# A change to a kernel

A Trainium2 kernel in raw Bass. Each change is traced through the code before it is run; then its result is given, and at the end why.

## The inputs

From the reference program:

~~~python
kernel_name = 'mk_flamingo_gated_d1_seqx_r2_c312c7'
~~~

The reference program's inputs, by name, type and shape:

~~~text
x: float32 [16, 224, 512]
ctx_1024: float32 [16, 750, 512]
g_xattn: float32 [1]
g_ffn: float32 [1]
L0_xattn_Wq: float32 [512, 512]
L0_xattn_Wk: float32 [512, 512]
L0_xattn_Wv: float32 [512, 512]
L0_xattn_Wo: float32 [512, 512]
L0_ffn_w1: float32 [8, 512, 2048]
L0_ffn_b1: float32 [8, 2048]
L0_ffn_w2: float32 [8, 2048, 512]
L0_ffn_b2: float32 [8, 512]
~~~

## The kernel

This version passes the check below. Parts that the changes do not touch are left out, as marked.

~~~python
from contextlib import ExitStack
import concourse.bass as bass
from concourse import mybir
F32 = mybir.dt.float32
F32R = mybir.dt.float32r
I32 = mybir.dt.int32
ALU = mybir.AluOpType
ACT = mybir.ActivationFunctionType
P = 128
HI, LO = 0, 1
TERMS = ((HI, HI), (HI, LO), (LO, HI))
RSQRT_SEED = float(0x5F3759DF)
EPS = 1e-5
def rsqrt_steps(nc, y, v, tmp, var):
    yield lambda: nc.vector.tensor_scalar(v, var, EPS, None, ALU.add)
    yield lambda: nc.vector.tensor_scalar(y.bitcast(I32), v.bitcast(I32), -0.5, RSQRT_SEED, ALU.mult, ALU.add)
    for _ in range(3):
        yield lambda: nc.vector.scalar_tensor_tensor(out=tmp, in0=y, scalar=-0.5, in1=y, op0=ALU.mult, op1=ALU.mult)
# ... lines 19 to 24 stand in the diff
    S = 3 * io["ctxT"].shape[3] // KT
    HEADS = 4
    HD = P // HEADS
    LT = L // 2
    SC = S // 3
    ST = S // 6
    STEPS = KT * 3
    SCALE = float(HD) ** -0.5
    E, C, _, _ = io["w1"].shape
    FC = 2 * P
# ... lines 35 to 70 stand in the diff
        if known(b, -1):
            return FILL_FIRST
        if known(b, 0):
            return FILL_0
# ... lines 75 to 81 stand in the diff
    def bank_of(b, kind, i):
        if known(b, 0):
# ... lines 84 to 87 left out
    def target(b, kind, i):
        return {"K": b + (i + AHEAD) // STEPS, "V": b + (i < 2), "Q": b + (i < KT), "T": b + 1}.get(kind, b - 1)
# ... lines 90 to 98 stand in the diff
        return (i + AHEAD) % STEPS
    def attends(b):
        return not isinstance(b, int) or 0 <= b < B
    def follows(b):
# ... lines 103 to 108 stand in the diff
        if not isinstance(value, int) or value > 0:
            eng.wait_ge(sem_, value)
    def alone(eng, sem_, value):
        at(eng, sem_, value)
        own(eng)
    def batches(eng, body):
        body(-1, -1, 1)
        body(0, 0, 0)
        body(1, 0, 1)
        for h in range(1, (B - 2) // 2):
            body(2 * h, h, 0)
            body(2 * h + 1, h, 1)
        body(B - 2, (B - 2) // 2, 0)
        body(B - 1, (B - 2) // 2, 1)
        body(B, B // 2, 0)
# ... lines 124 to 129 left out
    with ExitStack() as ctx:
        def sb(name, shape, dt=F32):
            return ctx.enter_context(nc.sbuf_tensor(name, shape, dt))
        def sem(name):
            return ctx.enter_context(nc.semaphore(name))
        scores_ps = ctx.enter_context(nc.psum_tensor("scores_ps", [P, HEADS, 512], F32))
        heads_ps = ctx.enter_context(nc.psum_tensor("heads_ps", [P, 512], F32))
# ... lines 137 to 141 left out
        q_stage = sb("q_stage", [P, 2, 2, L], F32R)
        k_st3 = sb("k_st3", [3 * HD, 3, HEADS, SC], F32R)
        q_st3 = sb("q_st3", [3 * HD, 2, HEADS, L], F32R)
        v_sb = sb("v_sb", [P, 8, D])
# ... lines 146 to 165 stand in the diff
        HALF = (KT // 2) * D
        probs_flat = probs[:].rearrange("p a h l -> p (a h l)")
# ... lines 168 to 186 left out
        xt = w["Q"][:].rearrange("p a t d -> p (a t d)")[:, 0:2 * KT * T].rearrange("p (a t l) -> p a t l", a=2, t=KT)
        xt_raw = [ctx_raw[:, r, 0:2 * T].rearrange("p (t l) -> p t l", t=2) for r in range(2)]
# ... lines 189 to 194 stand in the diff
        hid_ps = [fill_ps[:, 0, :], fill_ps[:, 1, :], fill_ps[:, 2, :], heads_ps[:]]
        def fill_bank(b, kind, i):
# ... lines 197 to 199 left out
        s_w_in = [sem(f"w_in{r}") for r in range(2 * len(w))]
        s_w_hi, s_w_lo = sem("w_hi"), sem("w_lo")
        s_ctx_in = [sem(f"ctx_in{r}") for r in range(2)]
        s_ctx_hi, s_ctx_lo = sem("ctx_hi_s"), sem("ctx_lo_s")
        s_x_in, s_xr_in, s_g_in, s_gate = sem("x_in"), sem("xr_in"), sem("g_in_s"), sem("gate_s")
# ... lines 205 to 217 stand in the diff
        s_k_st = [sem(f"k_stored{r}") for r in range(RING)]
        s_q_st = [sem(f"q_stored{mt}") for mt in range(KT)]
        s_scores, s_probs, s_av = sem("scores_full"), sem("probs_ready"), sem("av_done")
        s_o_hi, s_o_lo = sem("oT_hi"), sem("oT_lo")
        s_stat_st, s_x1T_st = sem("stat_stored"), sem("x1T_stored")
        s_norm_in, s_centred, s_normed = sem("norm_in"), sem("xt_centred"), sem("xt_normed")
        s_ew_in = {(m, r): sem(f"w{m}_in{r}") for m in (1, 2) for r in range(2)}
        s_ew_hi = {m: sem(f"w{m}_hi") for m in (1, 2)}
        s_ew_lo = {m: sem(f"w{m}_lo") for m in (1, 2)}
# ... lines 227 to 237 left out
        def _(sp):
            def load_ctx(n, h, par, c):
                alone(sp, s_ctx_lo, 3 * n + c - 1)
# ... lines 241 to 248 stand in the diff
                alone(sp, s_scores, STEPS * n + j - 2)
                for t, half in enumerate((HI, LO, HI)):
                    sp.dma_start(k_st3[t * HD:(t + 1) * HD, r].bitcast(F32),
                                 scr["k"][j % RING, half].rearrange("(j p) s -> p j s", p=HD)).then_inc(s_k_in[r], 16)
# ... lines 253 to 261 left out
            def body(b, h, par):
                nh, npar = (h, 1) if par == 0 else (h + 1, 0)
                for s in range(STEPS):
# ... lines 265 to 273 left out
                        expert_start()
                    if known(b, B - 1) and s == 5:
# ... lines 276 to 305 stand in the diff
                    alone(sp, s_x1T_st, 16 * NB)
                alone(sp, s_xt_lo, 2 * e)
# ... lines 308 to 314 left out
            def load_norm(e):
                if known(e, 0):
# ... lines 317 to 334 stand in the diff
                    alone(sp, s_av, STEPS * B)
                sp.dma_start(raw_of(e, 1, c), io["w1"][bass.ds(e, 1), c].rearrange("a p f -> p (a f)")
# ... lines 337 to 351 left out
            def expert(e):
                for c in range(C):
# ... lines 354 to 356 left out
                        load_w1(e, c)
# ... lines 358 to 363 stand in the diff
                    if c == 3 and not known(e, E - 1):
                        load_xt(e + 1)
                        load_norm(e + 1)
                    if c == 5:
# ... lines 368 to 371 left out
                        for i in range(NB):
                            sp.dma_start(resT[:, :, i * L:(i + 1) * L],
                                         scr["x1T"][bass.ds(e * NB + i, 1)].rearrange("b p t l -> p (b t) l")
                                         ).then_inc(s_res_in, 16)
# ... lines 376 to 382 stand in the diff
            load_w(4)
# ... lines 384 to 387 left out
            sp.dma_start(g_in[:, 0:1], io["g_xattn"].partition_broadcast(P)).then_inc(s_g_in, 16)
# ... lines 389 to 391 left out
            for dt in range(KT):
                sp.wait_ge(s_out, KT * (E - 1) + dt + 1)
                sp.dma_start(out[E - 1, :, dt, :], outT[:, dt, :]).then_inc(s_last_stored, 16)
            sp.wait_ge(s_last_stored, 16 * KT)
        @block.gpsimd
        def _(pool):
            nc.gpsimd.memset(ident[:], 0.0).then_inc(s_ident, 1)
# ... lines 399 to 404 stand in the diff
                at(pool, s_q_in[mt % 2], 16 * COPIES * (2 * n + mt // 2 - 1))
                own(pool)
                pool.dma_start(scr["q"][mt].rearrange("h p l -> p h l"), q_stage[:, mt % 2].bitcast(F32)
                               ).then_inc(s_q_st[mt], 16)
            def store_k(b, i):
                n, j = target(b, "K", i), step_of(i)
                alone(pool, done["K"], nth("K", b, i))
                at(pool, s_k_in[(j - RING) % 3], 16 * COPIES * (4 * n + (j - RING) // 3 + 1))
                own(pool)
# ... lines 414 to 438 stand in the diff
            for mt in range(KT):
                pool.wait_ge(s_q_st[mt], 16 * B)
            pool.wait_ge(s_stored, 16 * (E - 1))
        @block.tensor
        def _(pe):
            def three_terms(out_, lhsT, rhs, halves=None):
                for kt in range(KT):
                    if halves is not None and kt % (KT // 2) == 0:
                        pe.wait_ge(s_w_lo, halves + 2 * kt // KT + 1)
                    for t, (a, c) in enumerate(TERMS):
                        last = pe.matmul(out_, lhsT(kt, a), rhs(kt, c), start=(kt == 0 and t == 0),
                                         stop=(kt == KT - 1 and t == 2))
                return last
# ... lines 452 to 478 left out
            def heads(b, par, h):
# ... lines 480 to 482 left out
                for mt in (2 * h, 2 * h + 1):
                    cols = slice(mt % 2 * L, (mt % 2 + 1) * L)
                    for pair in range(3):
                        step = 3 * mt + pair
                        pe.wait_ge(s_probs, STEPS * b + step + 1)
                        for t in range(2):
                            for j in range(HEADS):
                                last = pe.matmul(heads_ps[j * HD:(j + 1) * HD, cols],
# ... lines 491 to 493 left out
                        last.then_inc(s_av, 1)
            def fill(b, kind, i):
                bank_free(b, kind, i)
                ps = fill_bank(b, kind, i)
                n = target(b, kind, i)
                if kind == "T":
# ... lines 500 to 506 stand in the diff
                    if mt == 0:
                        pe.wait_ge(s_ctx_lo, 3 * n + c + 1)
                    if known(b, -1) and step_of(i) == 0:
                        first = {"halves": 0}
                    last = three_terms(ps[:, 0:SC], lambda kt, a: w["K"][:, a, kt, mt * P:(mt + 1) * P],
                                       lambda kt, a: ctx_hl[:, c, a, kt, :], **first)
                elif kind == "V":
                    c, r = i % 6 // 2, i % 2
                    first = {}
                    if r == 0:
                        pe.wait_ge(s_ctx_lo, 3 * n + c + 1)
                    if known(b, -1):
                        first = {"halves": 4}
                    last = three_terms(ps[0:ST, :], lambda kt, a: ctx_hl[:, c, a, kt, r * ST:(r + 1) * ST],
                                       lambda kt, a: w["V"][:, a, kt, :], **first)
                elif kind == "Q":
                    if i == 0 and known(b, -1):
                        pe.wait_ge(done["T"], 2)
                    elif i == 0:
                        pe.wait_ge(s_x_lo, n)
                    first = {}
                    if known(b, -1) and i == 0:
# ... lines 529 to 548 stand in the diff
                    if attends(b):
                        scores(b, s)
                    if s == 0 and follows(b):
                        heads(b - 1, 1 - par, 1)
# ... lines 553 to 569 stand in the diff
            def hidden(e, c, k, halves=(0, 1)):
                slot = c % 2
                if 0 not in halves:
                    hidden_half(e, c, k, 1)
                    return
                if k == 0:
                    pe.wait_ge(s_ew_lo[1], C * e + c + 1)
                    if c == 0:
                        pe.wait_ge(s_xt_lo, 2 * (e + 1))
                bank = 2 * (c % 2) + k
                if known(e, 0) and bank == 3 and c == 1:
                    pe.wait_ge(s_o_lo, 2 * B)
                elif known(e, 0) and c < 2:
                    kind, i = [(kind, i) for _, kind, i in fills(B - 1) if bank_of(B - 1, kind, i) == bank][-1]
                    pe.wait_ge(done[kind], nth(kind, B - 1, i))
                at(pe, s_gelu, 2 * (C * e + c - 2) + k + 1)
                for half in halves:
                    hidden_half(e, c, k, half)
            def hidden_half(e, c, k, half):
                slot, bank = c % 2, 2 * (c % 2) + k
                for kt in range(half * KT // 2, (half + 1) * KT // 2):
                    for t, (a, d) in enumerate(TERMS):
                        last = pe.matmul(hid_ps[bank][:, 0:T], w1[:, slot, a, kt, k * P:(k + 1) * P], xt[:, d, kt, :],
                                         start=(kt == 0 and t == 0), stop=(kt == KT - 1 and t == 2))
                if half == 1:
                    last.then_inc(s_hid_full, 1)
            def y(e, c):
                slot = c % 2
                pe.wait_ge(s_ew_lo[2], C * e + c + 1)
                pe.wait_ge(s_h_lo, C * e + c + 1)
                if c == 0:
# ... lines 601 to 608 stand in the diff
                            last = pe.matmul(y_ps[:, dt, 0:T], w2[:, slot, a, k, dt * P:(dt + 1) * P],
                                             hid_hl[:, slot, d, k, :], start=(c == 0 and k == 0 and t == 0),
                                             stop=(c == C - 1 and k == 1 and t == 2))
                    last.then_inc(s_y, 1)
# ... lines 613 to 624 left out
        def _(act):
# ... lines 626 to 647 left out
            def leave(b, kind, i):
# ... lines 649 to 651 left out
                ps = fill_bank(b, kind, i)
                n = target(b, kind, i)
                if kind == "T":
                    nc.scalar.copy(xnT[:, HI, :, i * LT:(i + 1) * LT],
                                   ps[:, 0:KT * LT].rearrange("p (t l) -> p t l", l=LT)).then_inc(hi["T"], 1)
                elif kind == "K":
                    j = step_of(i)
                    at(act, s_k_st[(j - 3) % RING], 16 * (2 * n + (j - 3) // RING + 1))
                    nc.scalar.copy(k_stage[:, j % 3, HI, :], ps[:, 0:SC]).then_inc(hi["K"], 1)
# ... lines 661 to 681 stand in the diff
                nc.scalar.copy(v_sb[0:ST, v_place(1 - par if i < 2 else par, i % 6), :], fill_bank(b, "V", i)[0:ST, :]).then_inc(done["V"], 1)
            def body(b, h, par):
                nh, npar = (h, 1) if par == 0 else (h + 1, 0)
# ... lines 685 to 690 stand in the diff
                        o_hi(b, 0)
                    for kind, i in fills_at(b, s):
                        if kind == "V":
# ... lines 694 to 704 stand in the diff
                            ctx_hi(0, 0, 0, CTX_HI[s])
                        if s == 11:
                            act.wait_ge(s_g_in, 32)
                            nc.scalar.activation(gate[:], g_in[:], ACT.Tanh).then_inc(s_gate, 1)
# ... lines 709 to 721 left out
                        e_hi(0, 2, 0)
# ... lines 723 to 728 stand in the diff
                    act.wait_ge(full["Q"], 4 * B)
                for half in range(2):
                    act.wait_ge(s_normed, 2 * e + half + 1)
                    nc.scalar.copy(xt[:, HI, 2 * half:2 * half + 2, :], xt_raw[half]).then_inc(s_xt_hi, 1)
            def e_hi(e, m, c):
                slot = c % 2
# ... lines 735 to 771 left out
        def _(dve):
            def ctx_lo(n, par, c):
                dve.wait_ge(s_ctx_hi, 3 * n + c + 1)
                nc.vector.tensor_tensor(ctx_chunk(c, LO), ctx_raw[:, chunk_place(par, c)], ctx_chunk(c, HI).bitcast(F32),
                                        ALU.subtract).then_inc(s_ctx_lo, 1)
            def w_lo(n):
                dve.wait_ge(s_w_hi, n + 1)
# ... lines 779 to 824 stand in the diff
                bc = [x_mr[:, m, :].unsqueeze(1).broadcast_to([P, KT, L]) for m in range(2)]
                nc.vector.tensor_tensor(x_t, x_t, bc[0], ALU.subtract).then_inc(s_x_cent, 1)
                dve.wait_ge(s_x_cent, n)
                nc.vector.tensor_tensor(x_t, x_t, bc[1], ALU.mult).then_inc(s_x_norm, 1)
# ... lines 829 to 835 left out
            def leave(b, kind, i):
# ... lines 837 to 848 left out
                elif kind == "Q":
                    nc.vector.tensor_tensor(q_stage[:, i % 2, LO, :], ps[:, 0:L], q_stage[:, i % 2, HI, :].bitcast(F32),
                                            ALU.subtract).then_inc(done["Q"], 1)
                elif kind == "O":
                    dve.wait_ge(full["O"], nth("O", b, i))
                    if i == 0:
# ... lines 855 to 863 stand in the diff
                    if s == 0 and follows(b):
# ... lines 865 to 869 left out
                    if known(b, -1):
                        for n in W_LO.get(s, ()):
                            w_lo(n)
                        if s in CTX_LO:
# ... lines 874 to 891 stand in the diff
                            normalise(0)
# ... lines 893 to 901 left out
                        e_lo(0, 2, 0)
# ... lines 903 to 908 stand in the diff
                    nc.vector.tensor_tensor(xt[:, LO, 2 * half:2 * half + 2, :], xt_raw[half],
                                            xt[:, HI, 2 * half:2 * half + 2, :].bitcast(F32), ALU.subtract
                                            ).then_inc(s_xt_lo, 1)
            def e_lo(e, m, c):
                slot = c % 2
# ... lines 914 to 917 left out
            def split_hidden(e, c):
                slot = c % 2
# ... lines 920 to 954 left out
            def expert(e):
                first = known(e, 0)
# ... lines 957 to 960 left out
                for c in range(2 if first else 0, C):
                    if c + 1 < C:
# ... lines 963 to 968 stand in the diff
                        add_bias(e)
# ... lines 970 to 976 left out
def build(nc, io, out):
    B, L, D = io["x"].shape
    S = 3 * io["ctxT"].shape[3] * 128 // D
    scr = {
# ... lines 981 to 987 stand in the diff
           L0_ffn_w2, L0_ffn_b2):
# ... lines 989 to 992 left out
    E, F = L0_ffn_b1.shape
    D = L0_ffn_b2.shape[1]
    B, S, _ = ctx_1024.shape
# ... lines 996 to 1013 left out
    arrays, io = {}, {}
# ... lines 1015 to 1017 left out
        io[name] = nc.dram_tensor(f"{name}_in", a.shape, mb.dt.from_np(a.dtype), kind="ExternalInput").ap()
# ... lines 1019 to 1023 left out
~~~

## The check

Each version is built for the chip and then run in the instruction-level simulator with its race detector on. The run must end, and the outputs must be finite and agree with the reference within bounds. A version can fail by a data race, a semaphore race, a deadlock, NaN or inf, wrong values, a read of memory that it has not written, or a refusal by the build. The simulator fills memory that was never written with NaN and refuses most reads of bytes that still belong to an earlier tile.

## Change 1, to the kernel above

~~~diff
--- before.py
+++ after.py
@@ -19,6 +19,8 @@
         yield lambda: nc.vector.tensor_tensor(tmp, tmp, v, ALU.mult)
         yield lambda: nc.vector.scalar_tensor_tensor(out=y, in0=tmp, scalar=1.5, in1=y, op0=ALU.add, op1=ALU.mult)
 RSQRT_STEPS = 11
+FOLD_STEPS = 6
+MOMENT_STEPS = 3
 def flamingo_block(nc, io, scr, out):
     B, L, D = io["x"].shape
     KT = D // P
@@ -35,36 +37,39 @@
     T = B * L // E
     NB = T // L
     COPIES = 3
+    TB = 32
+    LB = L // TB
     AHEAD = 6
     RING = 6
     VISIT = STEPS // 2
     assert L == 2 * LT and S == 6 * ST and LT <= P and ST <= P and 2 * L <= 512
     assert T == NB * L and NB == 2 and KT == 4 and T <= 512 and C % 2 == 0 and C >= 4 and E >= 3
-    assert B >= 8 and B % 4 == 0 and STEPS == 12
-    FILL = [(1, "K", 0), (1, "O", 0), (2, "K", 1), (2, "O", 1), (3, "K", 2), (3, "V", 2), (3, "U", 0), (3, "U", 1),
+    assert B >= 8 and B % 4 == 0 and STEPS == 12 and L == TB * LB and 4 * LB <= TB
+    FILL = [(1, "K", 0), (1, "O", 0), (2, "K", 1), (2, "O", 1), (3, "K", 2), (3, "V", 2),
             (4, "K", 3), (4, "V", 3), (5, "V", 4), (5, "V", 5), (6, "K", 4), (7, "K", 5), (7, "K", 6), (7, "Q", 0),
-            (8, "K", 7), (8, "V", 0), (9, "K", 8), (9, "K", 9), (9, "S", 0), (9, "Q", 1), (10, "K", 10), (10, "V", 1),
+            (8, "K", 7), (8, "V", 0), (9, "K", 8), (9, "K", 9), (9, "Q", 1), (10, "K", 10), (10, "V", 1),
             (11, "K", 11), (11, "Q", 2), (11, "Q", 3)]
     FILL_FIRST = [(0, "K", 6), (1, "T", 0), (1, "T", 1), (2, "Q", 0), (3, "Q", 1), (4, "K", 7), (5, "K", 8), (6, "K", 9),
-                  (7, "V", 0), (8, "K", 10), (9, "K", 11), (9, "Q", 2), (9, "Q", 3),
-                  (9, "S", 1)]
+                  (7, "V", 0), (8, "K", 10), (9, "K", 11), (9, "Q", 2), (9, "Q", 3)]
     FILL_0 = [(0, "V", 7), (1, "K", 0), (1, "K", 1), (2, "V", 2), (3, "K", 2), (3, "V", 3), (4, "K", 3),
               (4, "V", 4), (5, "V", 5)] + [f for f in FILL if f[0] > 5]
     FILL_LAST = [(0, "K", 0), (0, "K", 1), (1, "K", 2), (1, "O", 0), (2, "K", 3), (2, "V", 2), (3, "O", 1),
-                 (3, "V", 3), (4, "V", 4), (5, "V", 5), (6, "K", 4), (7, "K", 5), (8, "U", 0), (9, "U", 1), (9, "S", 0)]
+                 (3, "V", 3), (4, "V", 4), (5, "V", 5), (6, "K", 4), (7, "K", 5)]
     K_FIRST = {i: n + 1 for n, i in enumerate(i for _, k, i in FILL_FIRST if k == "K")}
     BANK = {(k, i): g % 3 for g, (_, k, i) in enumerate(FILL)}
     BANK_FIRST = {(k, i): g % 3 for g, (_, k, i) in enumerate(FILL_FIRST)}
     BANK_0 = {(k, i): g % 3 for g, (_, k, i) in enumerate(FILL_0)}
-    BANK_BESIDE = {(k, i): g % 3 for g, (_, k, i) in enumerate(FILL_LAST)} | {("K", 4): 2, ("K", 5): 2, ("S", 0): 2, ("U", 0): 2, ("U", 1): 2}
-    BANK_LAST = {("O", 0): 0, ("O", 1): 1, ("U", 0): 2, ("U", 1): 3, ("S", 0): 0}
+    BANK_BESIDE = {(k, i): g % 3 for g, (_, k, i) in enumerate(FILL_LAST)} | {("K", 4): 2, ("K", 5): 2}
+    BANK_LAST = {("O", 0): 0, ("O", 1): 1}
     W_HI = {3: (4, 5), 5: (6, 7)}
     W_LO = {0: (2,), 1: (3,), 3: (4, 5), 5: (6, 7)}
     TURNS = {("T", 0): 24, ("Q", 0): 15}
     CTX_HI = {1: 2}
     CTX_LO = {1: 1, 2: 2}
     CTX_SPLITS = {5: 0, 6: 1, 7: 2}
-    HIDDEN_AT = {7: [(0, 0, 0)], 8: [(0, 0, 1)], 9: [(0, 1, 0)], 10: [(0, 1, 1)], 11: [(1, 0, 0), (1, 0, 1)]}
+    FOLD_AT = {-1: {7: (0,)}, 0: {6: (0,)}, B - 2: {3: (1,)}, B - 1: {4: (1,)}, B: {10: (1,)}}
+    FOLD_USUAL = {3: (1,), 4: (0,)}
+    HIDDEN_AT = {7: [(0, 0, 0)], 8: [(0, 0, 1)], 9: [(0, 1, 0)], 10: [(0, 1, 1)], 12: [(1, 0, 0), (1, 0, 1)]}
     def known(b, value):
         return isinstance(b, int) and b == value
     def fills(b):
@@ -75,7 +80,7 @@
         if known(b, B - 1):
             return FILL_LAST
         if known(b, B):
-            return [f for f in FILL if f[1] in "OU"] + [(11, "S", 0)]
+            return [f for f in FILL if f[1] == "O"]
         return FILL
     def fills_at(b, s):
         return [(k, i) for t, k, i in fills(b) if t == s]
@@ -90,9 +95,7 @@
     def nth(kind, b, i):
         if kind == "K":
             return K_FIRST[i] if known(b, -1) else STEPS * b + AHEAD + i + 1
-        if kind == "S":
-            return 1 if i == 1 else b + 2
-        return {"V": 6, "Q": KT, "T": 2, "O": 2, "U": 2}[kind] * target(b, kind, i) + tile_of(kind, i) + 1
+        return {"V": 6, "Q": KT, "T": 2, "O": 2}[kind] * target(b, kind, i) + tile_of(kind, i) + 1
     def tile_of(kind, i):
         return i % KT if kind == "Q" else i % 6 if kind == "V" else i
     def step_of(i):
@@ -103,6 +106,12 @@
         return not isinstance(b, int) or b > 0
     def prepares(b, ahead=1):
         return not isinstance(b, int) or b + ahead < B
+    def folds_at(b, s):
+        return FOLD_AT.get(b, FOLD_USUAL).get(s, ())
+    def whiches(b):
+        return [w for s in range(STEPS) for w in folds_at(b, s)]
+    def nth_fold(b, which):
+        return sum(len(whiches(n)) for n in range(-1, b)) + whiches(b).index(which) + 1
     def own(eng):
         eng.nop(nofuse=True)
     def at(eng, sem_, value):
@@ -146,20 +155,25 @@
         probs = sb("probs", [P, VISIT, HEADS, 2 * L])
         x_raw = sb("x_raw", [P, 2 * D])
         x_mr = sb("x_mr", [P, 2, L])
-        x_res = sb("x_res", [LT, 2, D])
-        x1 = x_res
+        x_res = sb("x_res", [P, KT, L])
+        x1T = x_res[:]
         x_t = x_raw[:, 0:KT * L].rearrange("p (t l) -> p t l", t=KT)
-        x1T = x_t
+        x_rows = x_raw[0:LT, 0:2 * D].rearrange("p (t d) -> p t d", t=2)
         xnT = sb("xnT", [P, 2, KT, L], F32R)
         oT = sb("oT", [P, 2, KT, L], F32R)
         ident = sb("ident", [P, P])
         g_in = sb("g_in", [P, 2])
         gate = sb("gate", [P, 2])
-        stats = sb("stats", [LT, 2, 2, 6])
-        mv = sb("mv", [LT, 2, 2, 2])
-        st_row = sb("st_row", [8, LT])
-        nv = sb("nv", [LT, 2, 2])
-        ntmp = sb("ntmp", [LT, 2, 2])
+        stats = sb("stats", [LT, 2, 6])
+        mv = sb("mv", [LT, 2, 2])
+        part = sb("part", [P, 2, 2, LB])
+        gath = sb("gath", [TB, P // TB, 2 * 2 * LB])
+        tot = sb("tot", [TB, 2, 2, LB])
+        st_col = sb("st_col", [TB, TB])
+        st_row = sb("st_row", [TB, TB])
+        nv = sb("nv", [LT, 2, LB])
+        ntmp = sb("ntmp", [LT, 2, LB])
+        st4 = st_col[:, 0:4 * LB].rearrange("p (w m k) -> p w m k", w=2, m=2)
         b1 = sb("b1_sb", [P, 2 * C])
         b2 = sb("b2_sb", [P, KT])
         gb2 = sb("gb2", [P, KT])
@@ -189,6 +203,9 @@
         hid = q_stage[:].rearrange("p r h l -> p (r h l)").rearrange("p (k l) -> p k l", k=2).bitcast(F32)
         hid_hl = ctx_hl[:].rearrange("p c a t s -> p (c a t s)")[:, 0:8 * T].rearrange("p (s a k l) -> p s a k l", s=2, a=2, k=2)
         norm = xnT[:].rearrange("p a t l -> p (a t l)")[:, 0:2 * T].rearrange("p (a l) -> p a l", a=2).bitcast(F32)
+        q_flat = q_stage[:].rearrange("p r h l -> p (r h) l").bitcast(F32)
+        def fold_in(b):
+            return x_t if known(b, B) else q_flat
         outT = probs_flat[:, 0:KT * T].rearrange("p (t l) -> p t l", t=KT)
         resT = probs_flat[:, SLOT:SLOT + KT * T].rearrange("p (t l) -> p t l", t=KT)
         y_ps = scores_ps
@@ -205,13 +222,14 @@
         s_ident = sem("ident_s")
         s_xn = sem("xn_ready")
         s_x1 = sem("x1_ready")
-        s_bn, s_aggr = [sem("bn_x"), sem("bn_x1")], [sem("aggr_x"), sem("aggr_x1")]
-        s_rsqrt, s_mv0 = sem("rsqrt_step"), sem("mv_cleared")
+        s_bn, s_aggr, s_rsqrt = sem("bn_x"), sem("aggr_x"), sem("rsqrt_step")
+        s_sq, s_fold, s_part_st, s_gath_in = sem("squares"), sem("fold_step"), sem("part_stored"), sem("gath_in")
+        s_tot, s_mom, s_stat, s_clear = sem("totals"), sem("moment_step"), sem("stat_rows"), sem("cleared")
         s_xT_in, s_mr_in, s_x_cent, s_x_norm = sem("xT_in"), sem("x_mr_in"), sem("x_centred"), sem("x_normed")
         s_x_hi, s_x_lo = sem("xnT_hi"), sem("xnT_lo")
-        full = {k: sem(f"full_{k}") for k in "TKVQOUS"}
+        full = {k: sem(f"full_{k}") for k in "TKVQO"}
         hi = {k: sem(f"hi_{k}") for k in "TKQ"}
-        done = {k: sem(f"done_{k}") for k in "TKVQUS"}
+        done = {k: sem(f"done_{k}") for k in "TKVQ"}
         done["O"] = s_x1
         s_k_in = [sem(f"k_in{r}") for r in range(3)]
         s_q_in = [sem(f"q_in{r}") for r in range(2)]
@@ -241,8 +259,6 @@
                 place = chunk_place(par, c)
                 sp.dma_start(ctx_raw[:, place], io["ctxT"][bass.ds(n, 1), c].rearrange("a p s -> p (a s)")
                              ).then_inc(s_ctx_in[place], 16)
-            def load_x(dst, b, s):
-                sp.dma_start(dst, io["x"][bass.ds(b, 1)].rearrange("a (t p) d -> p (a t) d", p=LT)).then_inc(s, 16)
             def gather_k(n, j):
                 r = j % 3
                 alone(sp, s_k_st[j % RING], 16 * (2 * n + j // RING + 1))
@@ -276,30 +292,35 @@
                         load_w1(0, 1)
                     if attends(b) and prepares(b) and s in (1, 2, 6):
                         load_ctx(b + 1, nh, npar, {1: 0, 2: 1, 6: 2}[s])
-                    if known(b, -1) and s == 4:
-                        alone(sp, full["T"], 2)
-                        load_x(x_res[:], 1, s_x_in)
-                    if s == 4 and attends(b) and prepares(b, 2):
-                        alone(sp, full["U"], 2 * b)
-                        alone(sp, s_bn[1], 2 * b)
-                        alone(sp, s_bn[0], 2 * (b + 2))
-                        load_x(x_res[:], b + 2, s_x_in)
+                    if s == {-1: 4, 0: 5}.get(b, 2) and prepares(b, 2):
+                        load_xT(b + 2)
+                    if s == {-1: 10, 0: 8}.get(b, 7) and not known(b, B):
+                        load_sums(b)
                     if s == (11 if known(b, B - 1) else 7) and attends(b):
-                        alone(sp, full["U"], 2 * b)
-                        alone(sp, s_bn[1], 2 * b)
-                        if prepares(b, 2):
-                            alone(sp, s_bn[0], 2 * (b + 3))
-                        load_x(x_res[:], b, s_xr_in)
-                    if s == 11 and prepares(b, 2):
-                        load_xT(b + 2)
+                        load_residual(b)
+                    if s == 2 and known(b, 0):
+                        load_mr(1)
+                    if s == 11 and not known(b, -1) and prepares(b, 2):
+                        load_mr(b + 2)
             def load_xT(n):
+                if n == 1:
+                    alone(sp, full["T"], 2)
                 alone(sp, s_x_lo, n - 1)
-                alone(sp, s_x1T_st, 16 * (n - 2))
                 sp.dma_start(x_t, io["xT"][bass.ds(n, 1)].rearrange("a p t l -> p (a t) l")).then_inc(s_xT_in, 16)
+            def load_mr(n):
+                alone(sp, s_x_norm, n - 1)
                 alone(sp, s_stat_st, 16 * n)
                 for m in range(2):
-                    sp.dma_start(x_mr[:, m, :], scr["stat"][m, bass.ds(n * L, L)].partition_broadcast(P)
-                                 ).then_inc(s_mr_in, 16)
+                    sp.dma_start(x_mr[:, m, :], scr["stat"][n, m * L:(m + 1) * L].partition_broadcast(P)).then_inc(s_mr_in, 16)
+            def load_residual(b):
+                alone(sp, s_x1T_st, 16 * b)
+                if b > 0:
+                    alone(sp, s_fold, FOLD_STEPS * nth_fold(b, 1))
+                sp.dma_start(x_res[:], io["xT"][b]).then_inc(s_xr_in, 16)
+            def load_sums(b):
+                alone(sp, s_part_st, 16 * (b + 2))
+                alone(sp, s_tot, b + 1)
+                sp.dma_start(gath[:], scr["part"].rearrange("(g i) c -> i g c", i=TB)).then_inc(s_gath_in, 16)
             def load_xt(e):
                 if known(e, 0):
                     alone(sp, s_ctx_lo, 3 * B)
@@ -317,18 +338,19 @@
                     alone(sp, full["Q"], KT * B)
                     alone(sp, s_stat_st, 16 * (NB + 2))
                 if known(e, 1):
+                    alone(sp, s_stat_st, 16 * B)
+                if known(e, E - 1):
                     alone(sp, s_stat_st, 16 * (B + 2))
                 alone(sp, s_normed, 2 * e)
                 for m in range(2):
                     for i in range(NB):
                         sp.dma_start(norm[:, m, i * L:(i + 1) * L],
-                                     scr["stat"][2 + m, bass.ds((e * NB + i + 3) * L, L)].partition_broadcast(P)
+                                     scr["stat"][bass.ds(e * NB + i + 3, 1), (2 + m) * L:(3 + m) * L].partition_broadcast(P)
                                      ).then_inc(s_norm_in, 16)
             def load_w1(e, c):
                 alone(sp, s_ew_lo[1], C * e + c - 1)
                 if known(e, 0) and c == 0:
                     alone(sp, s_x_lo, B - 1)
-                    alone(sp, s_x1T_st, 16 * (B - 2))
                 if known(e, 0) and c == 1:
                     alone(sp, s_xt_lo, 2)
                 if known(e, 0) and c > 1:
@@ -358,6 +380,8 @@
                     if c == 0 and not known(e, 0):
                         load_b1(e)
                     load_w2(e, c)
+                    if known(e, 0) and c == 2:
+                        load_sums(B)
                     if c == 2:
                         alone(sp, s_gb2, e)
                         sp.dma_start(b2[:], io["b2"][bass.ds(e, 1)].rearrange("a p f -> p (a f)")).then_inc(s_b2_in, 16)
@@ -376,7 +400,7 @@
             load_ctx(0, 0, 0, 0)
             load_w(0)
             load_w(1)
-            load_x(x_res[:], 0, s_x_in)
+            sp.dma_start(x_rows, io["x"][0].rearrange("(t p) d -> p t d", p=LT)).then_inc(s_x_in, 16)
             load_w(2)
             load_w(3)
             load_ctx(0, 0, 0, 1)
@@ -399,6 +423,8 @@
             pool.wait_ge(s_ident, 1)
             nc.gpsimd.affine_select(out=ident[:], in_=ident[:], compare_op=ALU.not_equal, fill=1.0, base=0,
                                     pattern=[[-1, P]], channel_multiplier=1).then_inc(s_ident, 1)
+            nc.gpsimd.memset(part[:], 0.0).then_inc(s_clear, 1)
+            nc.gpsimd.memset(st_col[:], 0.0).then_inc(s_clear, 1)
             def store_q(b, i):
                 n, mt = target(b, "Q", i), i % KT
                 alone(pool, done["Q"], nth("Q", b, i))
@@ -414,25 +440,36 @@
                 pool.dma_start(scr["k"][j % RING].rearrange("h p s -> p h s"), k_stage[:, j % 3].bitcast(F32)
                                ).then_inc(s_k_st[j % RING], 16)
             def body(b, h, par):
-                for _, kind, i in fills(b):
-                    if kind == "K":
-                        store_k(b, i)
-                    if kind == "Q":
-                        store_q(b, i)
-                    if (kind, i) == ("U", 1):
-                        alone(pool, done["U"], 2 * b)
-                        pool.dma_start(scr["x1T"][bass.ds(b - 1, 1)].rearrange("a p t l -> p (a t) l"), x1T
-                                       ).then_inc(s_x1T_st, 16)
-                    if kind == "S":
-                        alone(pool, done["S"], nth("S", b, i))
-                        slot = 1 if i == 1 else b + 2
-                        pool.dma_start(scr["stat"][:, bass.ds(slot * L, L)].rearrange("m (t p) -> m t p", p=LT), st_row[:]
-                                       ).then_inc(s_stat_st, 16)
+                if known(b, 0):
+                    store_stats(-1)
+                for s in range(STEPS):
+                    for kind, i in fills_at(b, s):
+                        if kind == "K":
+                            store_k(b, i)
+                        if kind == "Q":
+                            store_q(b, i)
+                        if (kind, i) == ("O", 1):
+                            alone(pool, s_x1, 2 * b)
+                            pool.dma_start(scr["x1T"][b - 1], x1T).then_inc(s_x1T_st, 16)
+                    if whiches(b) and s == max(FOLD_AT.get(b, FOLD_USUAL)):
+                        store_sums(b)
+                    if s == (9 if known(b, 0) else 8) and attends(b):
+                        store_stats(b)
+            def store_sums(b):
+                alone(pool, s_fold, FOLD_STEPS * nth_fold(b, whiches(b)[-1]))
+                if b > -1:
+                    alone(pool, s_gath_in, 16 * (b + 1))
+                pool.dma_start(scr["part"], part[:].rearrange("p w h k -> p (w h k)")).then_inc(s_part_st, 16)
+            def store_stats(b):
+                alone(pool, s_stat, b + 2)
+                pool.dma_start(scr["stat"][b + 2].rearrange("(c i) -> c i", i=TB), st_row[:]).then_inc(s_stat_st, 16)
             batches(pool, body)
+            store_stats(B)
             with pool.Fori(0, E - 1) as e:
                 alone(pool, s_out, KT * e + KT)
                 pool.dma_start(out[bass.ds(e, 1)].rearrange("a p t l -> p (a t) l"), outT).then_inc(s_stored, 16)
             pool.wait_ge(s_stat_st, 16 * (B + 2))
+            pool.wait_ge(s_part_st, 16 * (B + 2))
             pool.wait_ge(s_x1T_st, 16 * B)
             for r in range(RING):
                 pool.wait_ge(s_k_st[r], 16 * 2 * B)
@@ -500,7 +537,7 @@
                     if i == 0:
                         pe.wait_ge(s_xn, n + 1)
                     for kt in range(KT):
-                        last = pe.transpose(ps[:, kt * LT:(kt + 1) * LT], x_res[:, i, kt * P:(kt + 1) * P], ident[0:LT, 0:LT])
+                        last = pe.transpose(ps[:, kt * LT:(kt + 1) * LT], x_rows[:, i, kt * P:(kt + 1) * P], ident[0:LT, 0:LT])
                 elif kind == "K":
                     c, mt = step_of(i) % 3, step_of(i) // 3
                     first = {}
@@ -529,20 +566,15 @@
                         first = {"halves": 2}
                     last = three_terms(ps[:, 0:L], lambda kt, a: w["Q"][:, a, kt, i % KT * P:(i % KT + 1) * P],
                                        lambda kt, a: xnT[:, a, kt, :], **first)
-                elif kind == "O":
+                else:
                     if i == 0:
                         pe.wait_ge(s_o_lo, 2 * b)
                         if known(b, 1):
                             pe.wait_ge(s_w_lo, 8)
-                    last = three_terms(ps[0:LT, :], lambda kt, a: oT[:, a, kt, i * LT:(i + 1) * LT],
-                                       lambda kt, a: w["O"][:, a, kt, :])
-                elif kind == "S":
-                    pe.wait_ge(s_rsqrt, RSQRT_STEPS * (nth("S", b, i) + 1))
-                    last = pe.transpose(ps[0:8, 0:LT], mv[:].rearrange("p w m t -> p (w m t)"), ident[0:LT, 0:LT])
-                else:
-                    pe.wait_ge(s_x1, 2 * (b - 1) + i + 1)
-                    for kt in range(KT):
-                        last = pe.transpose(ps[:, kt * LT:(kt + 1) * LT], x1[:, i, kt * P:(kt + 1) * P], ident[0:LT, 0:LT])
+                    for half in range(2):
+                        dt = 2 * i + half
+                        last = three_terms(ps[:, half * L:(half + 1) * L],
+                                           lambda kt, a: w["O"][:, a, kt, dt * P:(dt + 1) * P], lambda kt, a: oT[:, a, kt, :])
                 last.then_inc(full[kind], 1)
             def body(b, h, par):
                 for s in range(STEPS):
@@ -553,17 +585,16 @@
                     if s == VISIT and attends(b):
                         heads(b, par, 0)
                     for kind, i in fills_at(b, s):
-                        if known(b, B) and (kind, i) == ("U", 0):
-                            hidden(0, 1, 1)
-                        if known(b, B) and kind == "S":
-                            hidden(0, 2, 0)
-                            hidden(0, 2, 1)
                         if known(b, -1) and (kind, i) in TURNS:
                             turns(TURNS[kind, i])
                         fill(b, kind, i)
                     if known(b, B - 1) or known(b, B) and s == 0:
                         for c, k, half in HIDDEN_AT.get(s + STEPS * (b - B + 1), ()):
                             hidden(0, c, k, (half,))
+                    if known(b, B) and s == 3:
+                        hidden(0, 1, 1)
+                        hidden(0, 2, 0)
+                        hidden(0, 2, 1)
             def turns(n):
                 for _ in range(n):
                     pe.transpose(heads_ps[:, 0:P], ident[:], ident[:])
@@ -601,8 +632,6 @@
                     at(pe, s_out, KT * e)
                     if known(e, 0):
                         pe.wait_ge(s_x1, 2 * B)
-                        pe.wait_ge(done["U"], 2 * B)
-                        pe.wait_ge(done["S"], B + 2)
                 for dt in range(KT):
                     for k in range(2):
                         for t, (a, d) in enumerate(TERMS):
@@ -661,21 +690,27 @@
                 elif kind == "Q":
                     mt = i % KT
                     at(act, s_q_st[(mt - 2) % KT], 16 * (n + mt // 2))
+                    if i == (2 if known(b, -1) else 0) and whiches(b):
+                        act.wait_ge(s_fold, FOLD_STEPS * nth_fold(b, whiches(b)[-1]))
                     nc.scalar.copy(q_stage[:, i % 2, HI, :], ps[:, 0:L]).then_inc(hi["Q"], 1)
-                elif kind == "S":
-                    at(act, s_stat_st, 16 * (nth("S", b, i) - 1))
-                    nc.scalar.copy(st_row[:], ps[0:8, 0:LT]).then_inc(done["S"], 1)
-                elif kind == "V":
+                else:
                     raise AssertionError("values leave by leave_v")
+            def square(b, which):
+                k = nth_fold(b, which)
+                if which == 0:
+                    act.wait_ge(s_xT_in, 16 * (b + 2))
                 else:
-                    if i == 0:
-                        at(act, s_x1T_st, 16 * (b - 1))
-                        if attends(b):
-                            act.wait_ge(s_x_lo, b + 1 if prepares(b) else B - 1)
-                        if known(b, B - 1):
-                            act.wait_ge(s_ew_lo[1], 1)
-                    nc.scalar.copy(x1T[:, :, i * LT:(i + 1) * LT],
-                                   ps[:, 0:KT * LT].rearrange("p (t l) -> p t l", l=LT)).then_inc(done["U"], 1)
+                    act.wait_ge(s_x1, 2 * b)
+                if known(b, B):
+                    act.wait_ge(s_ew_lo[1], 1)
+                elif known(b, -1):
+                    for mt in range(2):
+                        act.wait_ge(s_q_st[mt], 16)
+                else:
+                    for mt in range(KT):
+                        act.wait_ge(s_q_st[mt], 16 * (b + 1))
+                at(act, s_fold, FOLD_STEPS * (k - 1))
+                nc.scalar.activation(fold_in(b), x_t if which == 0 else x1T, ACT.Square).then_inc(s_sq, 1)
             def leave_v(b, par, i):
                 act.wait_ge(full["V"], nth("V", b, i))
                 at(act, s_av, STEPS * b)
@@ -685,6 +720,9 @@
                 for s in range(STEPS):
                     if attends(b):
                         sigmoid(b, s)
+                    if attends(b):
+                        for which in folds_at(b, s):
+                            square(b, which)
                     if s == 0 and follows(b):
                         o_hi(b - 1, 1)
                     if s == VISIT and attends(b):
@@ -694,11 +732,13 @@
                             leave_v(b, par, i)
                         else:
                             leave(b, kind, i)
-                    if s == 1 and attends(b) and prepares(b):
+                    if s == (4 if known(b, 0) else 1) and attends(b) and prepares(b):
                         act.wait_ge(s_x_norm, b + 1)
                         act.wait_ge(full["Q"], KT * (b + 1))
                         nc.scalar.copy(xnT[:, HI], x_t).then_inc(s_x_hi, 1)
                     if known(b, -1):
+                        for which in folds_at(b, s):
+                            square(b, which)
                         for n in W_HI.get(s, ()):
                             w_hi(n)
                         if s in CTX_HI:
@@ -723,6 +763,7 @@
                     if known(b, B) and s == 10:
                         e_hi(0, 2, 1)
                         gelu(0, 1)
+                        square(B, 1)
             def xt_hi(e):
                 at(act, s_hid_full, 2 * C * e)
                 if known(e, 0):
@@ -779,46 +820,69 @@
                 part = w["KQVO"[n // 2]][:, :, (n % 2) * KT // 2:(n % 2 + 1) * KT // 2, :]
                 nc.vector.tensor_tensor(part[:, LO], w_raw_3d[n], part[:, HI].bitcast(F32),
                                         ALU.subtract).then_inc(s_w_lo, 1)
-            def bn(which, n, src):
+            def rsqrt(done_, k, var, y, tmp):
+                for i, step in enumerate(rsqrt_steps(nc, var, y, tmp, var)):
+                    step().then_inc(done_, 1)
+                    dve.wait_ge(done_, k + i + 1)
+            def ln_first():
+                dve.wait_ge(s_x_in, 16)
                 for t in range(2):
-                    nc.vector.bn_stats(stats[:, which, t, :], src[:, t, :]).then_inc(s_bn[which], 1)
-            def aggr(which, n):
-                dve.wait_ge(s_bn[which], 2 * (n + 1))
+                    nc.vector.bn_stats(stats[:, t, :], x_rows[:, t, :]).then_inc(s_bn, 1)
+                dve.wait_ge(s_bn, 2)
                 for t in range(2):
                     own(dve)
-                    nc.vector.bn_aggr(mv[:, which, :, t], stats[:, which, t, :]).then_inc(s_aggr[which], 1)
-            def rsqrt(k, *aggregated):
-                for which, n in aggregated:
-                    dve.wait_ge(s_aggr[which], 2 * (n + 1))
-                var = mv[:, :, 1, :]
-                for i, step in enumerate(rsqrt_steps(nc, var, nv[:], ntmp[:], var)):
-                    step().then_inc(s_rsqrt, 1)
-                    dve.wait_ge(s_rsqrt, RSQRT_STEPS * k + i + 1)
-            def ln_first():
-                dve.wait_ge(s_x_in, 16)
-                bn(0, 0, x_res[:])
-                nc.vector.memset(mv[:], 0.0).then_inc(s_mv0, 1)
-                dve.wait_ge(s_mv0, 1)
-                aggr(0, 0)
-                rsqrt(0, (0, 0))
+                    nc.vector.bn_aggr(mv[:, :, t], stats[:, t, :]).then_inc(s_aggr, 1)
+                dve.wait_ge(s_aggr, 2)
+                rsqrt(s_rsqrt, 0, mv[:, 1, :], nv[:, 0, 0:2], ntmp[:, 0, 0:2])
                 for t in range(2):
-                    last = nc.vector.tensor_scalar(x_res[:, t, :], x_res[:, t, :], mv[:, 0, 0, t:t + 1],
-                                                   mv[:, 0, 1, t:t + 1], ALU.subtract, ALU.mult)
+                    last = nc.vector.tensor_scalar(x_rows[:, t, :], x_rows[:, t, :], mv[:, 0, t:t + 1],
+                                                   mv[:, 1, t:t + 1], ALU.subtract, ALU.mult)
                 last.then_inc(s_xn, 1)
-            def bn_x(n):
-                dve.wait_ge(s_x_in, 16 * (n + 1))
-                bn(0, n, x_res[:])
-            def bn_x1(b):
-                dve.wait_ge(s_x1, 2 * b)
-                bn(1, b - 1, x1)
-            def moments(b, i=0):
-                k = nth("S", b, i)
-                at(dve, full["S"], k - 1)
-                new = [(0, b + 2)] if prepares(b, 2) else []
-                new += [(1, b - 1)] if follows(b) else []
-                for which, n in new:
-                    aggr(which, n)
-                rsqrt(k, *new)
+            def fold(b, which):
+                k = FOLD_STEPS * (nth_fold(b, which) - 1)
+                src = x_t if which == 0 else x1T
+                t = fold_in(b)
+                pair = t.rearrange("p (w h) l -> p w h l", h=2)
+                if known(b, -1):
+                    dve.wait_ge(s_clear, 2)
+                dve.wait_ge(s_sq, nth_fold(b, which))
+                nc.vector.tensor_tensor(t[:, 0:2], t[:, 0:2], t[:, 2:4], ALU.add).then_inc(s_fold, 1)
+                dve.wait_ge(s_fold, k + 1)
+                nc.vector.tensor_tensor(t[:, 2:4], src[:, 0:2], src[:, 2:4], ALU.add).then_inc(s_fold, 1)
+                dve.wait_ge(s_fold, k + 2)
+                nc.vector.tensor_tensor(pair[:, :, 0], pair[:, :, 0], pair[:, :, 1], ALU.add).then_inc(s_fold, 1)
+                dve.wait_ge(s_fold, k + 3)
+                for h in range(2):
+                    nc.vector.transpose(pair[:, h, 1], pair[:, h, 0]).then_inc(s_fold, 1)
+                if b > -1:
+                    dve.wait_ge(s_part_st, 16 * (b + 1))
+                dve.wait_ge(s_fold, k + 5)
+                nc.vector.tensor_reduce(part[:, which], pair[:, :, 1].rearrange("p w (k i) -> p w k i", i=TB),
+                                        axis=mybir.AxisListType.X, op=ALU.add).then_inc(s_fold, 1)
+            def moments(b):
+                k = b + 1
+                lo, n = min(whiches(b)), len(whiches(b))
+                ws = slice(lo, lo + n)
+                mean, var = st4[:, ws, 0], st4[:, ws, 1]
+                tmp = ntmp[0:TB, ws]
+                dve.wait_ge(s_gath_in, 16 * (b + 2))
+                at(dve, s_stat, k)
+                nc.vector.tensor_reduce(tot[:].rearrange("p w h k -> p (w h k)")[:, 2 * LB * lo:2 * LB * (lo + n)],
+                                        gath[:, :, 2 * LB * lo:2 * LB * (lo + n)].rearrange("p g c -> p c g"),
+                                        axis=mybir.AxisListType.X, op=ALU.add).then_inc(s_tot, 1)
+                dve.wait_ge(s_tot, k + 1)
+                m = MOMENT_STEPS * k
+                nc.vector.tensor_scalar(mean, tot[:, ws, 1], 1.0 / D, None, ALU.mult).then_inc(s_mom, 1)
+                dve.wait_ge(s_mom, m + 1)
+                nc.vector.tensor_tensor(tmp, mean, mean, ALU.mult).then_inc(s_mom, 1)
+                dve.wait_ge(s_mom, m + 2)
+                nc.vector.scalar_tensor_tensor(out=var, in0=tot[:, ws, 0], scalar=1.0 / D, in1=tmp, op0=ALU.mult,
+                                               op1=ALU.subtract).then_inc(s_mom, 1)
+                dve.wait_ge(s_mom, m + 3)
+                rsqrt(s_rsqrt, RSQRT_STEPS * (k + 1), var, nv[0:TB, ws], tmp)
+                if k > 0:
+                    dve.wait_ge(s_stat_st, 16 * k)
+                nc.vector.transpose(st_row[:], st_col[:]).then_inc(s_stat, 1)
             def x_norm(n):
                 dve.wait_ge(s_xT_in, 16 * n)
                 dve.wait_ge(s_mr_in, 32 * n)
@@ -855,9 +919,10 @@
                         dve.wait_ge(s_xr_in, 16 * b)
                         if known(b, 1):
                             dve.wait_ge(s_gate, 1)
-                        at(dve, full["U"], 2 * (b - 1))
-                    nc.vector.scalar_tensor_tensor(out=x1[:, i, :], in0=ps[0:LT, :], scalar=gate[0:LT, 0:1],
-                                                   in1=x_res[:, i, :], op0=ALU.mult, op1=ALU.add).then_inc(s_x1, 1)
+                    tiles = slice(2 * i, 2 * i + 2)
+                    nc.vector.scalar_tensor_tensor(out=x1T[:, tiles], in0=ps[:, 0:2 * L].rearrange("p (t l) -> p t l", l=L),
+                                                   scalar=gate[:, 0:1], in1=x_res[:, tiles], op0=ALU.mult,
+                                                   op1=ALU.add).then_inc(s_x1, 1)
             def body(b, h, par):
                 nh, npar = (h, 1) if par == 0 else (h + 1, 0)
                 for s in range(STEPS):
@@ -874,18 +939,16 @@
                             ctx_lo(0, 0, CTX_LO[s])
                     elif s in CTX_SPLITS and attends(b) and prepares(b):
                         ctx_lo(b + 1, npar, CTX_SPLITS[s])
-                    if known(b, -1) and s == 8:
-                        bn_x(1)
-                        moments(b, 1)
-                    if s == (6 if known(b, B - 1) else 3) and follows(b):
-                        bn_x1(b)
-                    if s == 6 and attends(b) and prepares(b, 2):
-                        bn_x(b + 2)
-                    if s == 0 and attends(b) and prepares(b):
+                    if not known(b, B):
+                        for which in folds_at(b, s):
+                            fold(b, which)
+                    if known(b, 0) and s == 0:
+                        moments(-1)
+                    if s == (3 if known(b, 0) else 0) and attends(b) and prepares(b):
                         x_norm(b + 1)
-                    if s == 1 and attends(b) and prepares(b):
+                    if s == (4 if known(b, 0) else 1) and attends(b) and prepares(b):
                         x_lo(b + 1)
-                    if s == (6 if known(b, B - 1) else 7) and (attends(b) or known(b, B)):
+                    if s == (9 if known(b, 0) else 8) and attends(b):
                         moments(b)
                     if known(b, B - 1):
                         if s == 2:
@@ -903,6 +966,7 @@
                     if known(b, B) and s == 10:
                         e_lo(0, 2, 1)
                         split_hidden(0, 1)
+                        fold(B, 1)
             def xt_lo(e):
                 for half in range(2):
                     dve.wait_ge(s_xt_hi, 2 * e + half + 1)
@@ -963,6 +1027,8 @@
                         e_lo(e, 1, c + 1)
                     e_lo(e, 2, c)
                     split_hidden(e, c)
+                    if first and c == 3:
+                        moments(B)
                     if c == 5 and not known(e, E - 1):
                         normalise(e + 1)
                     if c == 6:
@@ -981,7 +1047,8 @@
         "k": nc.dram_tensor("k_scr", (6, 2, 128, S // 3), F32).ap(),
         "q": nc.dram_tensor("q_scr", (4, 2, 128, L), F32).ap(),
         "x1T": nc.dram_tensor("x1T_scr", (B, 128, D // 128, L), F32).ap(),
-        "stat": nc.dram_tensor("stat_scr", (4, (B + 3) * L), F32).ap(),
+        "part": nc.dram_tensor("part_scr", (128, 4 * (L // 32)), F32).ap(),
+        "stat": nc.dram_tensor("stat_scr", (B + 3, 32 * 32), F32).ap(),
     }
     flamingo_block(nc, io, scr, out)
 def kernel(x, ctx_1024, g_xattn, g_ffn, L0_xattn_Wq, L0_xattn_Wk, L0_xattn_Wv, L0_xattn_Wo, L0_ffn_w1, L0_ffn_b1,
~~~

### Trace

1. Hunks in order.
- Constants FOLD_STEPS 6, MOMENT_STEPS 3, TB, LB. The fill tables lose "U" and "S"; FOLD_AT, FOLD_USUAL, `folds_at`, `whiches`, `nth_fold` are new.
- `x_res` becomes [P, KT, L] and holds `x1T`; `x_rows` views `x_raw`. New buffers are `part`, `gath`, `tot`, `st_col`. `q_flat` views `q_stage`.
- Semaphores s_sq, s_fold, s_part_st, s_gath_in, s_tot, s_mom, s_stat, s_clear are new.
- SP gets `load_xT`, `load_mr`, `load_residual`, `load_sums` at new steps, and `load_norm` waits change.
- Pool gets two memsets, `store_sums`, `store_stats`.
- PE: O is produced transposed, U and S are gone, and hidden(0,1,1), (0,2,0), (0,2,1) move to s == 3 of B.
- ACT gets `square`. DVE gets `fold`, a new `moments`, and a new O exit.
- DRAM: `part` is new and `stat` becomes (B + 3, 1024).

2. Does the fold compute column sums? The square fills t0..t3. Step 1 adds t2, t3 into t0, t1. Step 2 puts src sums in t2, t3. Step 3 leaves squares in t0 and sums in t2. The transposes write t1 and t3. The Trainium skill's VectorE page says this transpose works in 32×32 blocks, so the reduction over i gives `part[32q+i, which, h, k]`, the sum over 32 partitions of column 32k+i. That makes six increments: 1+1+1+2+1. The wait k+5 precedes the reduction. It closes.

3. Do the layouts agree? `gath` is "(g i) c -> i g c"; summing g completes D. `tot[:, ws, 0]` holds squares and `tot[:, ws, 1]` sums, as `moments` uses them. `st_col` column w·2LB+m·LB+k transposes into a row, so flat offset w·2L+m·L+l matches `m * L` and `(2 + m) * L`. With LB ≤ 8, 4LB ≤ 32 fits. Unused columns come from the memset that `s_clear` 2 guards. Whichever `ws` is absent is zero or old, and the row is not read for it.

4. Counts. `whiches` is [0] at -1, [0] at 0, [1,0] for 1..B-3, and [1] for B-2, B-1, B. `nth_fold`: 1, 2, then (1,1)=3, (1,0)=4. ACT and DVE both take which 1 at s=3, then which 0 at s=4. In `moments`, k=b+1; s_rsqrt starts at 11(k+1) after the 11 of `ln_first`. `store_stats(b)` is the (b+2)th store and writes row b+2. All agree.

5. Is `q_stage` free? At -1, `square` waits s_q_st[0], [1] ≥ 16 at s=7, after Q0 and Q1. Q2 at s=9 waits s_fold 6. At b=1 all four waits are 32, satisfied by the stores of b=0. Q0 at s=7 waits the last fold. At b=B the view is `x_t` instead, behind s_ew_lo[1] ≥ 1. Closed on the printed lines; later `raw_of` places are left out.

6. Is `x_raw` safe? `x_rows` is transposed by T at step 1 of -1, and `load_xT(1)` waits full["T"] 2. Usual: `load_xT(b+2)` at s=2 waits s_x_lo b+1, raised at DVE s=1. At b=0 it is s=5 after x_lo at s=4. `x_norm(b+2)` rewrites x_t one body later, after the fold on the same engine, which waited s_sq. Closed. Whether weight staging once shared `x_raw` is in left-out lines.

7. Does the statistics cycle deadlock? At b=1: DVE fold s=4, pool `store_sums(1)` waits s_fold 24, SP s=7 waits s_part_st 48, DVE `moments(1)` s=8 waits s_gath_in 48, pool `store_stats(1)` waits s_stat 3, SP `load_mr(3)` s=11 waits s_stat_st 48 and s_x_norm 2. Each is raised earlier. First trip: `load_sums(-1)` at s=10, `moments(-1)` at s=0 of b=0, `load_mr(1)` at s=2, x_norm(1) at s=3. Last: `store_sums(B)` after fold s=10, `load_sums(B)` at c=2, `moments(B)` at c=3. No cycle appears.

8. `part` and `gath` reuse: the reduction waits s_part_st 16(b+1), the next part store waits s_gath_in 16(b+1), the next gath load waits s_tot b+1. Closed.

9. `x_res`: `load_residual(b)` waits s_x1T_st 16b and fold(b,1). The O exit of body b waits s_xr_in 16b. `store` waits s_x1 2b. In-place writing is elementwise. Closed.

10. O in PSUM: two groups of L columns in one bank, the second `start` coming after the first group has finished. The PSUM page says `first_mm` clears bits, not data. The values stand.

11. With U gone, does anything still order hidden(0,2,0) after the exit of ("O", 0)? U formerly waited s_x1. Now hidden(0,2,0) waits s_ew_lo[1] ≥ 3. That increment is DVE's e_lo(0,1,2), whose step is left out. It depends on a w1 load behind s_av 12B, so it plausibly follows the exits at s=1 and s=2, and VectorE is a strict FIFO. Not a shown fault.

12. `load_norm`: e=0 needs rows 3, 4 and waits count 4. e=1 needs 5, 6 and waits B ≥ 8. Up to e=E-2, rows reach B. Rows B+1, B+2 for E-1 need count B+2, now under `known(e, E - 1)`. Is that argument an int? `load_norm(e + 1)` is called by `expert(E - 2)`. If that trip runs in a register loop, `known` is false, the wait vanishes, and row B+2 is read with nothing printed ordering it behind pool's DMA. The Trainium skill's DMA page says only the completion semaphore orders such a pair. The loop that calls `expert` is left out, so neither reading is proved.

13. Legality: the square is ACT SBUF to SBUF; DVE operands start at partition 0; pool touches no PSUM. The fp32 transpose operands are whole 32 blocks.

14. Forecast: no printed line gives a certain fault. The riskiest access is the read of stat rows B+1 and B+2, closed by `alone(sp, s_stat_st, 16 * (B + 2))` if the last two experts carry known indices. If not, nothing printed orders it behind pool's DMA. The rest closes, so a pass is somewhat more likely.

Verdict before the run: it passes the check (chance of passing: 62 in 100).

### Result

The version passed the check. It also gave the right result on a Trainium2 chip.

## Why change 1 passed

A near version read memory that it had not written, or went out of bounds:

~~~text
RuntimeError: Attempt to read data for sbuf tensor part (id: 28) accessed memory that's partially uninitialized
~~~

From that version to this one (the hunks that bear on the fault; 4 others are left out):

~~~diff
--- before.py
+++ after.py
@@ -225,5 +225,5 @@
         s_bn, s_aggr, s_rsqrt = sem("bn_x"), sem("aggr_x"), sem("rsqrt_step")
         s_sq, s_fold, s_part_st, s_gath_in = sem("squares"), sem("fold_step"), sem("part_stored"), sem("gath_in")
-        s_tot, s_mom, s_stat = sem("totals"), sem("moment_step"), sem("stat_rows")
+        s_tot, s_mom, s_stat, s_clear = sem("totals"), sem("moment_step"), sem("stat_rows"), sem("cleared")
         s_xT_in, s_mr_in, s_x_cent, s_x_norm = sem("xT_in"), sem("x_mr_in"), sem("x_centred"), sem("x_normed")
         s_x_hi, s_x_lo = sem("xnT_hi"), sem("xnT_lo")
@@ -424,4 +424,6 @@
             nc.gpsimd.affine_select(out=ident[:], in_=ident[:], compare_op=ALU.not_equal, fill=1.0, base=0,
                                     pattern=[[-1, P]], channel_multiplier=1).then_inc(s_ident, 1)
+            nc.gpsimd.memset(part[:], 0.0).then_inc(s_clear, 1)
+            nc.gpsimd.memset(st_col[:], 0.0).then_inc(s_clear, 1)
             def store_q(b, i):
                 n, mt = target(b, "Q", i), i % KT
@@ -845,4 +844,6 @@
                 t = fold_in(b)
                 pair = t.rearrange("p (w h) l -> p w h l", h=2)
+                if known(b, -1):
+                    dve.wait_ge(s_clear, 2)
                 dve.wait_ge(s_sq, nth_fold(b, which))
                 nc.vector.tensor_tensor(t[:, 0:2], t[:, 0:2], t[:, 2:4], ALU.add).then_inc(s_fold, 1)
~~~

The easiest break is the first store of `part`. `FOLD_AT` gives -1 and 0 only which 0, so the `tensor_reduce` in `fold` writes `part[:, 0]`. `part[:, 1]` is first written by `fold(1, 1)`, in body 1. Yet `store_sums(-1)` sends all of it: `part[:].rearrange("p w h k -> p (w h k)")`.

This version writes those bytes with `nc.gpsimd.memset(part[:], 0.0).then_inc(s_clear, 1)`. `dve.wait_ge(s_clear, 2)` in `fold(-1, 0)` puts the clear before the DVE write. The store waits `s_fold` 6, which that fold raises, so the clear also precedes the DMA.

The near version lacks both memsets and the wait. Its message names `part` as "partially uninitialized", which matches a store with half the tensor written. The message gives no instruction, so `store_sums(-1)` is the likely reader. The deciding rule is the check's: a store may not read SBUF memory never written, even if the value is unused. Here it is unused: `moments` reduces only the `gath` columns of the folds present. The other memset, of `st_col`, serves the full 32 by 32 transpose in the same way; no run shows that case, since the near version stopped at `part`.

The trace in hindsight. The forecast was right, but the place the near version broke was not examined. Step 3 cites the memset only for unused `st_col` columns. Step 8 orders the reuse of `part` and `gath` and never asks who writes `part[:, 1]` before the first store. The counts in steps 4 and 7 recount correctly: 24 on `s_fold` and 48 on `s_part_st` for body 1. Steps 6, 11 and 12 rested partly on left-out lines: the weight staging, the step of `e_lo(0, 1, 2)`, and the loop calling `expert`. The pass means the simulator's race detector found no race there on its run, including the read of stat rows B+1 and B+2 that step 14 ranked riskiest.

To carry over. When a change stores or transposes a whole buffer of which early trips fill only part, list which slices are written before the first such read, and find the clear and the wait that order it before both the partial write and the read.
